# A change to a kernel

A Trainium2 kernel in raw Bass. Each change is traced through the code before it is run; then its result is given, and at the end why.

## The inputs

From the reference program:

~~~python
kernel_name = 'mk_decoder_preln_d1_seqx_r2_9893c3'
~~~

The reference program's inputs, by name, type and shape:

~~~text
x: float32 [8, 512, 512]
ctx_1024: float32 [8, 512, 512]
L0_attn_queries: float32 [4, 128, 512]
L0_attn_combiners: float32 [4, 512, 128]
L0_xattn_Wq: float32 [512, 512]
L0_xattn_bq: float32 [512]
L0_xattn_Wk: float32 [512, 512]
L0_xattn_bk: float32 [512]
L0_xattn_Wv: float32 [512, 512]
L0_xattn_bv: float32 [512]
L0_ffn_router_w: float32 [512, 16]
L0_ffn_router_b: float32 [16]
L0_ffn_w_gate: float32 [16, 512, 704]
L0_ffn_w_up: float32 [16, 512, 704]
L0_ffn_w_down: float32 [16, 704, 512]
L0_ffn_sw_gate: float32 [512, 704]
L0_ffn_sw_up: float32 [512, 704]
L0_ffn_sw_down: float32 [704, 512]
~~~

## The kernel

This version passes the check below. Parts that the changes do not touch are left out, as marked.

~~~python
from contextlib import ExitStack
import concourse.bass as bass
from concourse import mybir
F32 = mybir.dt.float32
F32R = mybir.dt.float32r
BF16 = mybir.dt.bfloat16
I32 = mybir.dt.int32
U32 = mybir.dt.uint32
U16 = mybir.dt.uint16
ALU = mybir.AluOpType
ACT = mybir.ActivationFunctionType
AX_X = mybir.AxisListType.X
P = 128
B, S, D = 8, 512, 512
NT = S // P
NC = D // P
H = NC
N = B * S
E, K, F = 16, 2, 704
CAP = -(-5 * N * K // (4 * E))
ET = CAP // P
NSLOT = E * ET
FC = -(-F // P)
FH = F - (FC - 1) * P
GU = 2 * (FC - 1) + 1
WC = GU + FC
PAD = CAP
EPS = 1e-5
SCALE = float(D) ** -0.5
BANKS = 8
ROWS = 98
XS = 3
def three_pass(pe, out, parts):
    last = None
    todo = []
    for lh, ll, rh, rl in parts:
        todo += [(lh, rh), (lh, rl), (ll, rh)]
    for i, (left, right) in enumerate(todo):
        last = pe.matmul(out, left, right, start=(i == 0), stop=(i == len(todo) - 1))
    return last
def build(nc, a):
    Y = nc.dram_tensor("tokens_normed", (N + PAD, 2 * D), U16, kind="Internal").ap()
    slots = nc.dram_tensor("slots", (E * CAP, 2), F32, kind="Internal").ap()
    with ExitStack() as ctx:
        def sb(name, shape, dt):
            return ctx.enter_context(nc.sbuf_tensor(name, shape, dt))
        base, _ = nc.bump_sbuf(ROWS * D * 4)
        placed = []
        def at(row, shape, dt=F32):
            placed.append(row)
            return nc.alloc_sbuf_tensor_at(f"buffer{len(placed)}", [P] + shape, dt, offset=base + int(row * D * 4))
        shared = {
# ... lines 53 to 55 left out
            "ps": [ctx.enter_context(nc.psum_tensor(f"ps{i}", [P, 512], F32)) for i in range(BANKS)],
# ... lines 57 to 59 left out
def phase1(nc, ctx, a, Y, shared, at):
    out = a["out"]
    ident, slot_list, slots = shared["ident"], shared["slot_list"], shared["slots"]
    ps = shared["ps"]
    def sb(name, shape, dt):
        return ctx.enter_context(nc.sbuf_tensor(name, shape, dt))
    def sem(name):
        return ctx.enter_context(nc.semaphore(name))
    BANK = {"Y1T": (0, 1, 2, 3), "V": (4, 5, 6, 7), "Q": (4, 5, 6, 7), "G": (1,), "YT": (2, 3, 4, 5),
            "T": (6, 7, 0, 1), "SC": (2, 3, 4, 5), "M": (7,), "PT": (0, 1, 2, 3), "A": (5, 6, 7, 0), "PV": (1, 2, 3, 4),
            "W": (5, 6, 7, 0), "KR": (4,), "QB": (2,), "LP": (6,), "LX": (7,), "X": (7,)}
    def bank_of(step, b, i=0):
        return ps[BANK[step][i]]
    s_mm = {k: ctx.enter_context(nc.semaphore(f"s_mm_{k}")) for k in BANK}
    s_ev = {k: ctx.enter_context(nc.semaphore(f"s_ev_{k}")) for k in BANK}
    def filled(eng, step, b, i=0):
        eng.wait_ge(s_mm[step], len(BANK[step]) * b + i + 1)
    def drained(eng, step, b, i=0):
        if 0 <= b < B:
            eng.wait_ge(s_ev[step], len(BANK[step]) * b + i + 1)
    WH, WL = at(22, [NC, D], F32R), at(26, [NC, D], F32R)
    VWH, VWL = at(30, [NC, D], F32R), at(34, [NC, D], F32R)
    QT = at(0, [H, H, P])
    CT = at(4, [H, H * P])
    key_row, bv_all = at(50, [D]), at(51, [D])
    rw = sb("rw", [P, NC, E], F32)
    rwp = sb("rwp", [P, NC, 2 * E], F32R)
    logits_T = sb("logits_T", [2 * E, S], F32)
    rb_all = sb("rb_all", [P, E], F32)
    bias_col = sb("bias_col", [P, 2 * NC], F32)
    qbias = sb("qbias", [P, 2 * NC + 1], F32)
    before = sb("before", [P, P], BF16)
# ... lines 92 to 100 left out
    G = at(12, [H * P])
    M = at(13, [H * P])
# ... lines 103 to 109 left out
    vh, vl = at(76, [NT, D], F32R), at(80, [NT, D], F32R)
# ... lines 111 to 113 left out
    def halves(b, t):
        return halves_last[t] if b == B - 1 else halves_rows[t % 2]
    def token_rows(first, odd, even, shape, dt=F32):
        parts = [at(row, shape, dt) for row in (first, odd, even)]
        return lambda b: parts[0 if b == 0 else 1 if b % 2 else 2]
# ... lines 119 to 122 left out
    def turned(b, t):
        return turned_rows[t] if b else turned_first[t]
    def token_halves(b, t):
        return tw(b)[:, :, t * P:(t + 1) * P].bitcast(U16).rearrange("p c (n two) -> p c n two", two=2)
# ... lines 127 to 145 left out
    s_w, s_small = sem("s_w"), sem("s_small")
# ... lines 147 to 153 left out
    s_vh = sem("s_vh")
# ... lines 155 to 167 left out
    s_cnt = sem("s_cnt")
    def sync(sp):
        def load_x(b):
            if b >= XS:
                sp.wait_ge(s_out, 16 * (b - XS + 1))
            sp.dma_start(x[b % XS][:], a["x"][b].rearrange("(t p) d -> p t d", p=P)).then_inc(s_x[b % XS], 16)
        for dst, src in ((bias_col[:, 0:NC], a["bq"].rearrange("(c p) -> p c", p=P)),
                         (bias_col[:, NC:2 * NC], a["bk"].rearrange("(c p) -> p c", p=P)),
                         (bv_all[:], a["bv"].partition_broadcast(P)),
                         (rb_all[:], a["rb"].partition_broadcast(P)),
                         (rw[:], a["rw"].rearrange("(c p) e -> p c e", p=P))):
            with nc.allow_non_contiguous_dma(reason="a few columns of biases"):
                sp.dma_start(dst, src).then_inc(s_small, 16)
        for j in range(NC):
            rows = slice(j * P, (j + 1) * P)
            sp.dma_start(wq_raw[:, j, :], a["WqT"][rows, :]).then_inc(s_wqk[j], 16)
            sp.dma_start(wk_raw[:, j, :], a["WkT"][rows, :]).then_inc(s_wqk[j], 16)
            if j == NC - 2:
                load_x(0)
        sp.dma_start(wv_raw[:], a["Wv"].rearrange("(c p) n -> p c n", p=P)).then_inc(s_wv, 16)
        sp.dma_start(CT[:], a["CT"]).then_inc(s_w, 16)
        sp.dma_start(QT[:], a["QT"]).then_inc(s_w, 16)
        def step(name, b):
            if name == "C":
                if b >= 1:
                    sp.wait_ge(s_cl, NC * b)
                sp.dma_start(craw[:], a["ctxT"][b].rearrange("(c p) k -> p c k", p=P)).then_inc(s_c, 16)
                if b == 0:
                    for first in range(1, XS):
                        load_x(first)
            if name == "TURN":
                if b == 0:
                    sp.wait_ge(s_out, 16 * (B - 1))
                    for stored in s_yout:
                        sp.wait_ge(stored, 16 * NT * (B - 1) // 2)
                for t in range(NT):
                    sp.dma_start_transpose(turned(b, t)[:], Y[b * S + t * P:b * S + (t + 1) * P, :])\
                        .then_inc(s_turn, 16)
            if name == "PV":
                rows = slice(b * S, (b + 1) * S)
                sp.wait_ge(s_base, NT * (b + 1))
                sp.wait_ge(s_out, 16 * b)
                sp.dma_start(out[rows, :].rearrange("(t p) d -> p t d", p=P), x[b % XS][:]).then_inc(s_out, 16)
                for t in range(NT):
                    sp.wait_ge(s_halves, NT * b + t + 1)
                    sp.dma_start(Y[b * S + t * P:b * S + (t + 1) * P, :],
                                 halves(b, t)[:].rearrange("p two d -> p (two d)")).then_inc(s_yout[t % 2], 16)
                if b + XS < B:
                    load_x(b + XS)
        return step
    def gpsimd(pool):
        n_pool = [0]
        def link(ins):
            n_pool[0] += 1
            ins.then_inc(s_pool, 1)
            pool.wait_ge(s_pool, n_pool[0])
# ... lines 224 to 235 left out
        for k in range(K):
            pool.iota(pairs[:, :, k, :, 0].bitcast(I32), [[S, B], [P, NT]], 0, 1).then_inc(s_const, 1)
        pool.memset(vh[:, 0, :].bitcast(F32), 0.0).then_inc(s_zero, 1)
        pool.wait_ge(s_zero, 1)
        for dst, dt in ((Y, U16), (out, F32)):
# ... lines 241 to 249 left out
        def step(name, b):
            if name == "C":
                if b >= 1:
                    filled(pool, "SC", b - 1, NT - 1)
                for c in range(NC):
                    pool.wait_ge(s_ch, NC * b + c + 1)
                    pool.tensor_tensor(cl[:, c, :], craw[:, c, :], ch[:, c, :].bitcast(F32),
                                       ALU.subtract).then_inc(s_cl, 1)
            if name == "PV":
                if b < B - 2:
                    pool.wait_ge(s_stat[0], b + 3)
                else:
                    drained(pool, "V", b + 1, NT - 1)
                for t in range(NT):
                    pool.wait_ge(s_y2, NT * b + t + 1)
                    pool.tensor_tensor(x[b % XS][:, t, :], x[b % XS][:, t, :], y2[:, t, :],
                                       ALU.add).then_inc(s_base, 1)
                if b == B - 1:
                    pool.wait_ge(s_ttop, NT)
                    pool.wait_ge(s_tlow, NT)
                for t in range(NT):
                    n = NT * b + t
                    if n >= 2:
                        pool.wait_ge(s_yout[t % 2], 16 * (n // 2))
                    words = y2[:, t, :].bitcast(U16).rearrange("p (d two) -> p d two", two=2)
                    for half in range(2):
                        last = pool.tensor_copy(halves(b, t)[:, half, :], words[:, :, 1 - half])
                    last.then_inc(s_halves, 1)
            if name == "LN1":
                for t in range(NT):
                    pool.wait_ge(s_y1, NT * b + t + 1)
                    pool.tensor_tensor(x[b % XS][:, t, :], x[b % XS][:, t, :], bv_all[:], ALU.add)\
                        .then_inc(s_xb, 1)
            if name == "SCATTER":
                pool.wait_ge(s_pair, 2 * (b + 1))
                if b == 0:
                    pool.wait_ge(s_fill, 16)
                for k in range(K):
                    for t in range(NT):
                        pool.indirect_dma_start(slots[:, :], bass.IndirectOffsetOnAxis(ap=slot_u[:, b, k, t:t + 1], axis=0),
                                                pairs[:, b, k, t, :], None, bounds_check=E * CAP - 1,
                                                oob_is_err=False).then_inc(s_scat, 16)
        return step
    def scalar(act):
        def copy(dst, src):
            return act.activation(dst, src, ACT.Copy)
        def normalise(k, dst, b, done):
            act.wait_ge(s_stat[k], b + 1)
            for t in range(NT):
                act.activation(dst[:, t, :], x[b % XS][:, t, :], ACT.Identity, bias=shift[k][:, t:t + 1],
                               scale=rstd[k][:, t:t + 1]).then_inc(done, 1)
        def normalise_x2(b):
            if b >= 1:
                act.wait_ge(s_halves, NT * b)
                act.wait_ge(s_base, NT * b)
            normalise(2, y2, b, s_y2)
        def step(name, b):
# ... lines 307 to 365 left out
            if name == "G":
                filled(act, "G", b)
                bank = bank_of("G", b, 0)
                copy(G[:], bank[:]).then_inc(s_ev["G"], 1)
                for c in range(NC):
                    filled(act, "YT", b, c)
                    bank = bank_of("YT", b, c)
                    copy(yT[:, c, :], bank[:]).then_inc(s_ev["YT"], 1)
            if name == "SC":
                for t in range(NT):
# ... lines 376 to 378 left out
                    act.activation(prob[:, t, :], bank[:], ACT.Exp, bias=nbias[:, t:t + 1],
                                         scale=SCALE, accum_out=rsum[:, t:t + 1]).then_inc(s_ev["SC"], 1)
            if name == "PT":
                for c in range(NT):
                    filled(act, "PT", b, c)
                    bank = bank_of("PT", b, c)
                    copy(ph[:, c, :], bank[:]).then_inc(s_ph, 1)
            if name == "C":
                act.wait_ge(s_c, 16 * (b + 1))
                if b >= 1:
                    filled(act, "SC", b - 1, NT - 1)
                for c in range(NC):
                    copy(ch[:, c, :], craw[:, c, :]).then_inc(s_ch, 1)
            if name == "V":
                for t in range(NT):
                    filled(act, "V", b, t)
                    bank = bank_of("V", b, t)
                    copy(vh[:, t, :], bank[:]).then_inc(s_vh, 1)
                    if t == 1 and b >= 1:
                        normalise_x2(b - 1)
        return step
    def vector(dve):
        n_dve = [0]
        def link(ins):
            n_dve[0] += 1
            ins.then_inc(s_dve, 1)
            dve.wait_ge(s_dve, n_dve[0])
        def inverse_deviation(k):
            link(dve.tensor_tensor(veps[:], mv[:, :, 1], eps_col[:].to_broadcast([P, NT]), ALU.add))
            link(dve.scalar_tensor_tensor(rstd[k][:].bitcast(I32), veps[:].bitcast(I32), 1, flip[:],
                                          ALU.logical_shift_right, ALU.bitwise_xor))
            link(dve.tensor_tensor(rstd[k][:].bitcast(I32), rstd[k][:].bitcast(I32), magic[:], ALU.add))
            for _ in range(3):
                link(dve.tensor_tensor(rt[:], rstd[k][:], rstd[k][:], ALU.mult))
                link(dve.scalar_tensor_tensor(rt[:], rt[:], -0.5, veps[:], ALU.mult, ALU.mult))
                link(dve.scalar_tensor_tensor(rstd[k][:], rt[:], 1.5, rstd[k][:], ALU.add, ALU.mult))
        def statistics(b, t):
            return dve.bn_stats(stats[:, t, :], x[b % XS][:, t, :])
        def deviations(k, b, used, counted=False):
            if not counted:
                for t in range(NT):
                    last = statistics(b, t)
                link(last)
            for t in range(NT):
                last = dve.bn_aggr(mv[:, t, :], stats[:, t, :])
            link(last)
            dve.wait_ge(used, NT * b)
            inverse_deviation(k)
            dve.scalar_tensor_tensor(shift[k][:], mv[:, :, 0], -1.0, rstd[k][:], ALU.mult, ALU.mult)\
                .then_inc(s_stat[k], 1)
        def key_row_ready(b):
            dve.wait_ge(s_y1, NT * (b + 1))
            if b >= 1:
                filled(dve, "PT", b - 1, NT - 1)
        def key_row_and_statistics(b, t):
            last = dve.tensor_tensor_reduce(krow_products[:, t, :], y[:, t, :], key_row[:], 1.0, 0.0,
                                            ALU.mult, ALU.add, krow[:, t:t + 1])
            if b + 1 < B:
                if t == 0:
                    dve.wait_ge(s_x[(b + 1) % XS], 16 * ((b + 1) // XS + 1))
                last = statistics(b + 1, t)
            if t == NT - 1:
                link(last)
        def key_row_bias():
            dve.tensor_tensor(krow[:], krow[:], qbias[:, 2 * NC:2 * NC + 1].to_broadcast([P, NT]), ALU.add)\
                .then_inc(s_krow, 1)
# ... lines 445 to 449 left out
        def step(name, b):
# ... lines 451 to 460 left out
            if name == "WV":
# ... lines 462 to 465 left out
                dve.wait_ge(s_rw, 1)
                dve.tensor_tensor(rwp[:, :, E:2 * E], rw[:], rwp[:, :, 0:E].bitcast(F32), ALU.subtract).then_inc(s_rw, 1)
            if name == "TOK":
                dve.wait_ge(s_turn, 16 * NT * (b + 1))
                for t in range(NT):
                    dve.tensor_copy(token_halves(b, t)[:, :, :, 0], turned(b, t)[:, NC:2 * NC, :]).then_inc(s_tlow, 1)
                for t in range(NT):
                    cols = slice(t * P, (t + 1) * P)
                    dve.wait_ge(s_th, NT * b + t + 1)
                    dve.tensor_tensor(tl(b)[:, :, cols], tw(b)[:, :, cols], th(b)[:, :, cols].bitcast(F32),
                                      ALU.subtract).then_inc(s_tl, 1)
            if name == "QB":
                filled(dve, "QB", 0)
                bank = bank_of("QB", b, 0)
                dve.tensor_copy(qbias[:], bank[:, 0:2 * NC + 1]).then_inc(s_ev["QB"], 1)
                drained(dve, "QB", 0)
            if name == "ST0":
# ... lines 483 to 490 left out
            if name == "A":
                for t in range(NT):
                    filled(dve, "A", b, t)
                    bank = bank_of("A", b, t)
                    dve.tensor_tensor(x[b % XS][:, t, :], bank[:], x[b % XS][:, t, :], ALU.add).then_inc(s_ev["A"], 1)
            if name == "LN1":
                drained(dve, "A", b, NT - 1)
                deviations(1, b, s_y1)
            if name == "V":
                if b >= 1:
                    key_row_ready(b)
                for t in range(NT):
                    if b >= 1:
                        key_row_and_statistics(b, t)
                    dve.wait_ge(s_vh, NT * b + t + 1)
                    bank = bank_of("V", b, t)
                    dve.tensor_tensor(vl[:, t, :], bank[:], vh[:, t, :].bitcast(F32), ALU.subtract)\
                        .then_inc(s_ev["V"], 1)
                if b >= 1:
                    key_row_bias()
            if name == "Y1T":
                for c in range(NC):
                    dve.wait_ge(s_y1h, NC * b + c + 1)
                    filled(dve, "Y1T", b, c)
                    bank = bank_of("Y1T", b, c)
                    dve.tensor_tensor(y1l[:, c, :], bank[:], y1h[:, c, :].bitcast(F32), ALU.subtract)\
                        .then_inc(s_ev["Y1T"], 1)
            if name == "Q":
                for c in range(NC):
# ... lines 520 to 522 left out
                    dve.scalar_tensor_tensor(ql[:, c, :], bank[:], qbias[:, 2 * c:2 * c + 1],
                                               qh[:, c, :].bitcast(F32), ALU.add, ALU.subtract)\
                        .then_inc(s_ev["Q"], 1)
            if name == "SC":
                dve.wait_ge(s_krow, b + 1)
                for t in range(NT):
# ... lines 529 to 532 left out
                    dve.tensor_scalar(nbias[:, t:t + 1], mr[:, t:t + 1], krow[:, t:t + 1], -SCALE,
                                      ALU.subtract, ALU.mult).then_inc(s_nb, 1)
            if name == "PT":
                for c in range(NT):
# ... lines 537 to 539 left out
                    dve.tensor_tensor(pl[:, c, :], bank[:], ph[:, c, :].bitcast(F32), ALU.subtract)\
                        .then_inc(s_ev["PT"], 1)
            if name == "PV":
                drained(dve, "SC", b, NT - 1)
# ... lines 544 to 605 left out
    def tensor(pe):
        def f32_group(out, pairs):
            for i, (left, right) in enumerate(pairs):
                last = pe.matmul(out, left, right, start=(i == 0), stop=(i == len(pairs) - 1))
            return last
        def transposes(step, b, src, c):
            for t in range(NT):
                last = pe.transpose(bank_of(step, b, c)[:, t * P:(t + 1) * P], src[:, t, c * P:(c + 1) * P],
                                    ident[:])
            last.then_inc(s_mm[step], 1)
        pe.wait_ge(s_const, 8)
        def step(name, b):
            if name == "INIT":
# ... lines 619 to 625 left out
                pe.wait_ge(s_bkb, 1)
                pe.wait_ge(s_small, 16 * 5)
                f32_group(bank_of("KR", b)[:], [(M[:, j * P:(j + 1) * P], wq_raw[:, j, :])
                                                for j in range(NC)]).then_inc(s_mm["KR"], 1)
# ... lines 630 to 637 left out
            if name == "V":
                if b == 0:
                    pe.wait_ge(s_wh, NC + 1)
                pe.wait_ge(s_cl, NC * (b + 1))
                drained(pe, "PV", b - 1, 3)
                drained(pe, "A", b, 2)
                for t in range(NT):
                    cols = slice(t * P, (t + 1) * P)
                    parts = [(ch[:, c, cols], cl[:, c, cols], VWH[:, c, :], VWL[:, c, :]) for c in range(NC)]
                    three_pass(pe, bank_of("V", b, t)[:], parts).then_inc(s_mm["V"], 1)
            if name == "Y1T":
                pe.wait_ge(s_y1, NT * (b + 1))
                if b == 0:
# ... lines 651 to 654 left out
                    transposes("Y1T", b, y, c)
            if name == "Q":
                drained(pe, "Y1T", b, NC - 1)
                if b == 0:
                    drained(pe, "W", 0, NC - 1)
                for c in range(NC):
                    drained(pe, "V", b, c)
                    cols = slice(c * P, (c + 1) * P)
                    parts = [(WH[:, j, cols], WL[:, j, cols], y1h[:, j, :], y1l[:, j, :]) for j in range(NC)]
                    three_pass(pe, bank_of("Q", b, c)[:], parts).then_inc(s_mm["Q"], 1)
            if name == "LP":
                pe.wait_ge(s_tl, NT * (b + 1))
                drained(pe, "LP", b - 1)
# ... lines 668 to 696 left out
                              start=True, stop=True).then_inc(s_mm["T"], 1)
            if name == "SC":
                drained(pe, "Q", b, NC - 1)
                drained(pe, "YT", b + 1, 3)
                for t in range(NT):
                    cols = slice(t * P, (t + 1) * P)
                    three_pass(pe, bank_of("SC", b, t)[:], [(qh[:, c, cols], ql[:, c, cols], ch[:, c, :], cl[:, c, :])
                                                            for c in range(NC)]).then_inc(s_mm["SC"], 1)
            if name == "X":
                pe.wait_ge(s_pick, b + 1)
                drained(pe, "LX", b)
                pe.wait_ge(s_cnt, b)
                for t in range(NT):
# ... lines 710 to 731 left out
                        cols = slice(h * P, (h + 1) * P)
                        last = pe.matmul(bank_of("A", b, t)[:, cols], yT[:, h, t * P:(t + 1) * P], M[:, cols],
                                         start=True, stop=True)
                    last.then_inc(s_mm["A"], 1)
            if name == "PV":
                drained(pe, "PT", b, NT - 1)
                for t in range(NT):
                    cols = slice(t * P, (t + 1) * P)
                    three_pass(pe, bank_of("PV", b, t)[:], [(ph[:, c, cols], pl[:, c, cols], vh[:, c, :], vl[:, c, :])
                                                            for c in range(NT)]).then_inc(s_mm["PV"], 1)
        return step
    return {"sync": sync, "gpsimd": gpsimd, "scalar": scalar, "vector": vector, "tensor": tensor,
            "filled": filled, "drained": drained, "s_cl": s_cl, "s_krow": s_krow, "s_xb": s_xb, "s_base": s_base,
            "s_yout": s_yout, "s_out": s_out, "s_scat": s_scat, "s_turn": s_turn, "s_ttop": s_ttop, "s_tlow": s_tlow,
            "s_tl": s_tl, "th": th, "tl": tl}
def phase2(nc, ctx, a, Y, shared, at, attn):
    out = a["out"]
    slot_list, slots = shared["slot_list"], shared["slots"]
    filled, drained = attn["filled"], attn["drained"]
    RING = 22
    RAW = 6
    TMP = 3
    TURN_AT = RAW + 4
    def sem(name):
        return ctx.enter_context(nc.semaphore(name))
    ps = shared["ps"]
    gate_bank = [ps[0], ps[2]]
    up_bank = [ps[1], ps[3]]
# ... lines 760 to 764 left out
    xp = [at(62 + t, [2 * NC, P], U16) for t in range(ET)]
    xh, xl, xw = at(52, [NC, CAP], F32R), at(84, [NC, CAP], F32R), at(84, [NC, CAP])
    hh, hl = at(68, [FC, CAP], F32R), at(75.5, [FC - 1, CAP], F32R)
    silu = [at(row, [512]) for row in (50, 67, 83)]
    ht = [at(row, [512]) for row in (96, 97, 51)]
    ost = at(89, [ET, D])
    s_raw = [sem(f"t_raw{i}") for i in range(RAW)]
    s_wh, s_wl = sem("t_wh"), sem("t_wl")
    s_xg, s_xp, s_xtop, s_xlow = sem("t_xg"), sem("t_xp"), sem("t_xtop"), sem("t_xlow")
    s_xh, s_xl = sem("t_xh"), sem("t_xl")
    s_gu, s_silu, s_ht, s_hh, s_hl = sem("t_gu"), sem("t_silu"), sem("t_ht"), sem("t_hh"), sem("t_hl")
    s_down, s_ost = sem("t_down"), sem("t_ost")
    s_list = sem("t_list")
    s_add = [sem(f"t_add{i}") for i in range(ET)]
    groups = [(0, g, NT, g == B - 1) for g in range(B)] + [(1 + e, e, ET, True) for e in range(E)]
    NG = len(groups)
    tiles_of = [tiles for _, _, tiles, _ in groups]
    tiles_before = [sum(tiles_of[:g]) for g in range(NG + 1)]
    gathered = [sum(tiles for job, _, tiles, _ in groups[:g] if job > 0) for g in range(NG + 1)]
    def cuts(g):
        n = tiles_of[g] * P
        return [(0, n)] if n <= 512 else [(0, n // 2), (n // 2, n // 2)]
    units = [(g, c, j) for g in range(NG) for c in range(FC) for j in range(len(cuts(g)))]
    unit_no = {u: n for n, u in enumerate(units)}
    n_chunks = (1 + E) * WC
    FIRST = RING - RAW
    ahead = {"V": [("WEIGHTS", (0, 2))], "Q": [("WEIGHTS", (2, 6)), ("TURN", 0)], "SC": [("WEIGHTS", (6, 8))],
             "PT": [("TOK", 0), ("WEIGHTS", (8, FIRST))]}
    order = []
    for i in range(-1, B):
        steps = [("Y1T", i), ("V", i), ("ST0", i + 1), ("LN0", i + 1), ("INIT", i + 1), ("Q", i), ("G", i + 1),
                 ("T", i + 1), ("WV", i + 1), ("QB", i + 1), ("SC", i), ("M", i + 1), ("PT", i),
                 ("C", i + 1), ("A", i + 1), ("LN1", i + 1), ("PV", i), ("LN2", i)]
        if i == -1:
            steps.remove(("C", 0))
            steps.insert(steps.index(("WV", 0)), ("C", 0))
            steps.append(("V", 0))
        if i == 0:
            steps.remove(("V", 0))
        for name, b in steps:
# ... lines 805 to 820 left out
    def ring_slot_free(eng, n):
        if n < 4:
            filled(eng, "A", B - 1, NT - 1)
        elif n < 6:
            eng.wait_ge(attn["s_cl"], NC * B)
        elif n < 8:
            eng.wait_ge(attn["s_out"], 16 * (B - 2))
        elif n < 16:
            filled(eng, "Q", B - 1, NC - 1)
        else:
            for stored in attn["s_yout"]:
                eng.wait_ge(stored, 16 * NT * B // 2)
            if n >= 17:
                eng.wait_ge(s_gu, unit_no[(0, FC - 1, 0)] + 1)
    def split_after(g, step):
        job, _, _, last = groups[g]
        if g == 0 and step == 3:
            return list(range(FIRST, WC))
        if g == 1 and step == 3:
            return list(range(WC, RING))
        if not last:
            return []
        done = range(GU, WC) if step == "down" else range(2 * step, min(2 * step + 2, GU))
        return [job * WC + i + RING for i in done if job * WC + i + RING < n_chunks]
    def wait_last_use(eng, n):
        job, i = divmod(n, WC)
        g = B - 1 + job
        if i < GU:
            eng.wait_ge(s_gu, unit_no[(g, i // 2, len(cuts(g)) - 1)] + 1)
        else:
            eng.wait_ge(s_down, tiles_before[g + 1])
    def adds_of(g, t):
        return sum(tiles > t for tiles in tiles_of[:g])
    def rows_of(c):
        return P if c < FC - 1 else FH
    def tail(g):
        after = tiles_of[g + 1] if g + 1 < NG and groups[g + 1][0] > 0 else 0
        for t in range(max(tiles_of[g], after)):
            if t < after:
                yield "x", g + 1, t
            if t < tiles_of[g]:
                yield "down", g, t
    def halves_of(t):
        return xw[:, :, t * P:(t + 1) * P].bitcast(U16).rearrange("p c (n two) -> p c n two", two=2)
    def expert_tokens_free(eng, g):
        eng.wait_ge(s_gu, unit_no[(g - 1, FC - 1, len(cuts(g - 1)) - 1)] + 1)
    def sync(sp):
        step = attn["sync"](sp)
        def turn_tokens(g):
            sp.wait_ge(s_xg, 16 * gathered[g + 1])
            if gathered[g]:
                sp.wait_ge(s_xtop, gathered[g])
                sp.wait_ge(s_xlow, gathered[g])
            for t in range(ET):
                sp.dma_start_transpose(xp[t][:], xn[:, t, :]).then_inc(s_xp, 16)
        def load_tokens(g):
            sp.wait_ge(attn["s_ttop"], NT * g)
            sp.wait_ge(attn["s_tlow"], NT * g)
            if g >= 2:
                sp.wait_ge(s_gu, unit_no[(g - 2, FC - 1, 0)] + 1)
            step("TURN", g)
        def load_weights(n):
            if n >= RAW:
                sp.wait_ge(s_wl, n - RAW + 1)
            elif n == 0:
                filled(sp, "M", B - 1)
            job, i = divmod(n, WC)
            sp.dma_start(wraw[n % RAW][:], a["wts"][job, :, i * D:(i + 1) * D]).then_inc(s_raw[n % RAW], 16)
# ... lines 889 to 896 left out
                step(name, b)
        for stored in attn["s_yout"]:
            sp.wait_ge(stored, 16 * NT * B // 2)
        sp.wait_ge(attn["s_out"], 16 * B)
        for g in range(1, B):
            load_tokens(g)
            if g == 3:
                for n in range(RING, RING + RAW):
                    load_weights(n)
        sp.wait_ge(attn["s_scat"], 16 * K * NT * B)
        sp.dma_start(slot_list[:].rearrange("p (e t) k -> p e (t k)", e=E),
                     slots.rearrange("(e p t) k -> p e (t k)", e=E, t=ET)).then_inc(s_list, 16)
        for n in range(RING, n_chunks):
# ... lines 910 to 915 left out
    def gpsimd(pool):
        step = attn["gpsimd"](pool)
        def split(n):
            pool.wait_ge(s_wh, n + 1)
            pool.tensor_tensor(wl[n % RING][:], wraw[n % RAW][:], wh[n % RING][:].bitcast(F32),
                               ALU.subtract).then_inc(s_wl, 1)
        def rows_at(e, t):
            return bass.IndirectOffsetOnAxis(ap=slot_list[:, e * ET + t, 0:1].bitcast(U32), axis=0)
        def gather(g):
            if g == B:
                pool.wait_ge(s_gu, unit_no[(B - 2, FC - 1, 0)] + 1)
            else:
                pool.wait_ge(s_xp, 16 * gathered[g])
            for t in range(ET):
                pool.indirect_dma_start(xn[:, t, :], None, Y[:, :], rows_at(groups[g][1], t),
                                        bounds_check=N + PAD - 1).then_inc(s_xg, 16)
# ... lines 932 to 937 left out
        for g, (job, part, tiles, last) in enumerate(groups):
            if g >= B and g + 1 < NG:
                gather(g + 1)
            for c in range(FC):
                for n in split_after(g, c):
                    split(n)
                if (g, c) in scatter_after:
                    step("SCATTER", scatter_after[g, c])
                if (g, c) == (B - 1, 1):
                    for stored in attn["s_yout"]:
                        pool.wait_ge(stored, 16 * NT * B // 2)
                    pool.wait_ge(s_list, 16)
                    gather(B)
            for t in range(tiles):
                pool.wait_ge(s_ost, tiles_before[g] + t + 1)
# ... lines 953 to 966 left out
    def scalar(act):
        step = attn["scalar"](act)
        def copy(dst, src):
            return act.activation(dst, src, ACT.Copy)
        def split(n):
            act.wait_ge(s_raw[n % RAW], 16 * (n // RAW + 1))
            if n >= RING:
                wait_last_use(act, n - RING)
            else:
                ring_slot_free(act, n)
            copy(wh[n % RING][:], wraw[n % RAW][:]).then_inc(s_wh, 1)
        def x_top(g, t):
            copy(halves_of(t)[:, :, :, 1], xp[t][:, 0:NC, :]).then_inc(s_xtop, 1)
        def x_hi(g, t):
            cols = slice(t * P, (t + 1) * P)
            n = gathered[g] + t
            act.wait_ge(s_xtop, n + 1)
            act.wait_ge(s_xlow, n + 1)
            copy(xh[:, :, cols], xw[:, :, cols]).then_inc(s_xh, 1)
        def h_hi(u):
            g, c, j = units[u]
            first, n = cuts(g)[j]
            act.wait_ge(s_ht, u + 1)
            copy(hh[0:rows_of(c), c, first:first + n], ht[u % TMP][0:rows_of(c), 0:n]).then_inc(s_hh, 1)
        for name, b in order:
            if name == "WEIGHTS":
                for n in range(*b):
                    split(n)
            elif name not in ("RAW",):
                step(name, b)
        act.wait_ge(attn["s_xb"], NT * B)
        for g in range(NG):
            for c in range(FC):
                for j, (first, n) in enumerate(cuts(g)):
                    u = unit_no[(g, c, j)]
                    if u >= TMP:
                        act.wait_ge(s_ht, u - TMP + 1)
                    act.wait_ge(s_gu, u + 1)
                    bank = gate_bank[u % 2] if c < FC - 1 else up_bank[u % 2]
# ... lines 1006 to 1028 left out
    def vector(dve):
        step = attn["vector"](dve)
        def x_low(g, t):
            dve.tensor_copy(halves_of(t)[:, :, :, 0], xp[t][:, NC:2 * NC, :]).then_inc(s_xlow, 1)
        def x_lo(g, t):
            n = gathered[g] + t
            dve.wait_ge(s_xh, n + 1)
            cols = slice(t * P, (t + 1) * P)
            dve.tensor_tensor(xl[:, :, cols], xw[:, :, cols], xh[:, :, cols].bitcast(F32), ALU.subtract)\
                .then_inc(s_xl, 1)
        def h_lo(u):
            g, c, j = units[u]
            first, n = cuts(g)[j]
            rows = rows_of(c)
            lo = hl[:, c] if c < FC - 1 else hh[FH:P, c]
            dve.wait_ge(s_hh, u + 1)
            dve.tensor_tensor(lo[:, first:first + n], ht[u % TMP][0:rows, 0:n],
                              hh[0:rows, c, first:first + n].bitcast(F32), ALU.subtract).then_inc(s_hl, 1)
        for name, b in order:
            if name not in ("RAW", "WEIGHTS"):
                step(name, b)
        for g, (job, part, _, _) in enumerate(groups):
            for c in range(FC):
                for j, (first, n) in enumerate(cuts(g)):
                    u = unit_no[(g, c, j)]
                    if u >= TMP:
                        dve.wait_ge(s_hl, u - TMP + 1)
                    dve.wait_ge(s_silu, u + 1)
                    rows = slice(0, P) if c < FC - 1 else slice(FH, 2 * FH)
                    dve.tensor_tensor(ht[u % TMP][0:rows_of(c), 0:n], up_bank[u % 2][rows, 0:n],
                                      silu[u % TMP][0:rows_of(c), 0:n], ALU.mult).then_inc(s_ht, 1)
                    if u > unit_no[(g, 0, 0)]:
                        h_lo(u - 1)
                    for name, b in router.get((g, c), []):
                        step(name, b)
            h_lo(u)
            for what, gx, t in tail(g):
                if what == "x":
                    if t == 0:
                        dve.wait_ge(s_xp, 16 * gathered[gx + 1])
                        expert_tokens_free(dve, gx)
                        x_low(gx, t)
                    if t + 1 < ET:
                        x_low(gx, t + 1)
                    x_lo(gx, t)
                    continue
                n = tiles_before[g] + t
                dve.wait_ge(s_down, n + 1)
                if n == 0:
                    dve.wait_ge(attn["s_out"], 16 * B)
                if adds_of(g, t):
                    dve.wait_ge(s_add[t], 16 * adds_of(g, t))
                if job == 0:
                    dve.tensor_copy(ost[:, t, :], down_bank[n % 2][:]).then_inc(s_ost, 1)
                else:
                    if n == tiles_before[B]:
                        dve.wait_ge(s_list, 16)
                    gate = slot_list[:, part * ET + t, 1:2]
                    dve.tensor_scalar(ost[:, t, :], down_bank[n % 2][:], gate, None, ALU.mult).then_inc(s_ost, 1)
    def tensor(pe):
        step = attn["tensor"](pe)
# ... lines 1090 to 1144 left out
def kernel(x, ctx_1024, L0_attn_queries, L0_attn_combiners, L0_xattn_Wq, L0_xattn_bq, L0_xattn_Wk, L0_xattn_bk,
# ... lines 1146 to 1150 left out
    def chunks(gate, up, down):
        j = gate.shape[0]
        full = (FC - 1) * P
        g = gate.reshape(j, NC, P, F)
        u = up.reshape(j, NC, P, F)
        pairs = np.stack([g[..., :full].reshape(j, NC, P, FC - 1, P), u[..., :full].reshape(j, NC, P, FC - 1, P)], 4)
        pairs = pairs.transpose(0, 2, 3, 4, 1, 5).reshape(j, P, (GU - 1) * D)
        mixed = np.concatenate([g[..., full:], u[..., full:]], 3).transpose(0, 2, 1, 3).reshape(j, P, D)
        d = np.concatenate([down, down[:, F - FH:]], 1).reshape(j, FC, P, D).transpose(0, 2, 1, 3)
        return np.concatenate([pairs, mixed, d.reshape(j, P, FC * D)], 2)
# ... lines 1161 to 1177 left out
    args = {k: nc.dram_tensor(f"in_{k}", v.shape, F32, kind="ExternalInput").ap() for k, v in arrays.items()}
    args["out"] = nc.dram_tensor("out_tokens", (N + PAD, D), F32, kind="ExternalOutput").ap()
# ... lines 1180 to 1183 left out
~~~

## The check

Each version is built for the chip and then run in the instruction-level simulator with its race detector on. The run must end, and the outputs must be finite and agree with the reference within bounds. A version can fail by a data race, a semaphore race, a deadlock, NaN or inf, wrong values, a read of memory that it has not written, or a refusal by the build. The simulator fills memory that was never written with NaN and refuses most reads of bytes that still belong to an earlier tile.

## Change 1, to the kernel above

~~~diff
--- before.py
+++ after.py
@@ -68,6 +68,11 @@
     BANK = {"Y1T": (0, 1, 2, 3), "V": (4, 5, 6, 7), "Q": (4, 5, 6, 7), "G": (1,), "YT": (2, 3, 4, 5),
             "T": (6, 7, 0, 1), "SC": (2, 3, 4, 5), "M": (7,), "PT": (0, 1, 2, 3), "A": (5, 6, 7, 0), "PV": (1, 2, 3, 4),
             "W": (5, 6, 7, 0), "KR": (4,), "QB": (2,), "LP": (6,), "LX": (7,), "X": (7,)}
+    LATE = {"V1": 1, "V2": 2, "V3": 3}
+    def value_tiles(name, b):
+        if name == "V":
+            return range(NT) if b < B - 1 else [0]
+        return [LATE[name]] if name in LATE else []
     def bank_of(step, b, i=0):
         return ps[BANK[step][i]]
     s_mm = {k: ctx.enter_context(nc.semaphore(f"s_mm_{k}")) for k in BANK}
@@ -171,17 +176,20 @@
             if b >= XS:
                 sp.wait_ge(s_out, 16 * (b - XS + 1))
             sp.dma_start(x[b % XS][:], a["x"][b].rearrange("(t p) d -> p t d", p=P)).then_inc(s_x[b % XS], 16)
-        for dst, src in ((bias_col[:, 0:NC], a["bq"].rearrange("(c p) -> p c", p=P)),
-                         (bias_col[:, NC:2 * NC], a["bk"].rearrange("(c p) -> p c", p=P)),
-                         (bv_all[:], a["bv"].partition_broadcast(P)),
-                         (rb_all[:], a["rb"].partition_broadcast(P)),
-                         (rw[:], a["rw"].rearrange("(c p) e -> p c e", p=P))):
-            with nc.allow_non_contiguous_dma(reason="a few columns of biases"):
-                sp.dma_start(dst, src).then_inc(s_small, 16)
+        def small_loads():
+            for dst, src in ((bias_col[:, 0:NC], a["bq"].rearrange("(c p) -> p c", p=P)),
+                             (bias_col[:, NC:2 * NC], a["bk"].rearrange("(c p) -> p c", p=P)),
+                             (bv_all[:], a["bv"].partition_broadcast(P)),
+                             (rb_all[:], a["rb"].partition_broadcast(P)),
+                             (rw[:], a["rw"].rearrange("(c p) e -> p c e", p=P))):
+                with nc.allow_non_contiguous_dma(reason="a few columns of biases"):
+                    sp.dma_start(dst, src).then_inc(s_small, 16)
         for j in range(NC):
             rows = slice(j * P, (j + 1) * P)
             sp.dma_start(wq_raw[:, j, :], a["WqT"][rows, :]).then_inc(s_wqk[j], 16)
             sp.dma_start(wk_raw[:, j, :], a["WkT"][rows, :]).then_inc(s_wqk[j], 16)
+            if j == 0:
+                small_loads()
             if j == NC - 2:
                 load_x(0)
         sp.dma_start(wv_raw[:], a["Wv"].rearrange("(c p) n -> p c n", p=P)).then_inc(s_wv, 16)
@@ -259,7 +267,7 @@
                 if b < B - 2:
                     pool.wait_ge(s_stat[0], b + 3)
                 else:
-                    drained(pool, "V", b + 1, NT - 1)
+                    drained(pool, "V", b + 1, 0)
                 for t in range(NT):
                     pool.wait_ge(s_y2, NT * b + t + 1)
                     pool.tensor_tensor(x[b % XS][:, t, :], x[b % XS][:, t, :], y2[:, t, :],
@@ -389,13 +397,12 @@
                     filled(act, "SC", b - 1, NT - 1)
                 for c in range(NC):
                     copy(ch[:, c, :], craw[:, c, :]).then_inc(s_ch, 1)
-            if name == "V":
-                for t in range(NT):
-                    filled(act, "V", b, t)
-                    bank = bank_of("V", b, t)
-                    copy(vh[:, t, :], bank[:]).then_inc(s_vh, 1)
-                    if t == 1 and b >= 1:
-                        normalise_x2(b - 1)
+            for t in value_tiles(name, b):
+                filled(act, "V", b, t)
+                bank = bank_of("V", b, t)
+                copy(vh[:, t, :], bank[:]).then_inc(s_vh, 1)
+                if t == (1 if b < B - 1 else 0) and b >= 1:
+                    normalise_x2(b - 1)
         return step
     def vector(dve):
         n_dve = [0]
@@ -496,18 +503,23 @@
             if name == "LN1":
                 drained(dve, "A", b, NT - 1)
                 deviations(1, b, s_y1)
+            def residual(t):
+                dve.wait_ge(s_vh, NT * b + t + 1)
+                bank = bank_of("V", b, t)
+                dve.tensor_tensor(vl[:, t, :], bank[:], vh[:, t, :].bitcast(F32), ALU.subtract)\
+                    .then_inc(s_ev["V"], 1)
             if name == "V":
                 if b >= 1:
                     key_row_ready(b)
                 for t in range(NT):
                     if b >= 1:
                         key_row_and_statistics(b, t)
-                    dve.wait_ge(s_vh, NT * b + t + 1)
-                    bank = bank_of("V", b, t)
-                    dve.tensor_tensor(vl[:, t, :], bank[:], vh[:, t, :].bitcast(F32), ALU.subtract)\
-                        .then_inc(s_ev["V"], 1)
+                    if t in value_tiles(name, b):
+                        residual(t)
                 if b >= 1:
                     key_row_bias()
+            if name in LATE:
+                residual(LATE[name])
             if name == "Y1T":
                 for c in range(NC):
                     dve.wait_ge(s_y1h, NC * b + c + 1)
@@ -641,7 +653,10 @@
                 pe.wait_ge(s_cl, NC * (b + 1))
                 drained(pe, "PV", b - 1, 3)
                 drained(pe, "A", b, 2)
-                for t in range(NT):
+            if name in LATE:
+                drained(pe, "Q", b, LATE[name])
+            if name == "V" or name in LATE:
+                for t in value_tiles(name, b):
                     cols = slice(t * P, (t + 1) * P)
                     parts = [(ch[:, c, cols], cl[:, c, cols], VWH[:, c, :], VWL[:, c, :]) for c in range(NC)]
                     three_pass(pe, bank_of("V", b, t)[:], parts).then_inc(s_mm["V"], 1)
@@ -658,7 +673,8 @@
                 if b == 0:
                     drained(pe, "W", 0, NC - 1)
                 for c in range(NC):
-                    drained(pe, "V", b, c)
+                    if b < B - 1 or c == 0:
+                        drained(pe, "V", b, c)
                     cols = slice(c * P, (c + 1) * P)
                     parts = [(WH[:, j, cols], WL[:, j, cols], y1h[:, j, :], y1l[:, j, :]) for j in range(NC)]
                     three_pass(pe, bank_of("Q", b, c)[:], parts).then_inc(s_mm["Q"], 1)
@@ -768,6 +784,9 @@
     silu = [at(row, [512]) for row in (50, 67, 83)]
     ht = [at(row, [512]) for row in (96, 97, 51)]
     ost = at(89, [ET, D])
+    IN_PSUM = [ps[6], ps[7]]
+    def product_of(u):
+        return IN_PSUM[u % 2] if units[u][0] >= B - 1 else ht[u % TMP]
     s_raw = [sem(f"t_raw{i}") for i in range(RAW)]
     s_wh, s_wl = sem("t_wh"), sem("t_wl")
     s_xg, s_xp, s_xtop, s_xlow = sem("t_xg"), sem("t_xp"), sem("t_xtop"), sem("t_xlow")
@@ -795,6 +814,9 @@
         steps = [("Y1T", i), ("V", i), ("ST0", i + 1), ("LN0", i + 1), ("INIT", i + 1), ("Q", i), ("G", i + 1),
                  ("T", i + 1), ("WV", i + 1), ("QB", i + 1), ("SC", i), ("M", i + 1), ("PT", i),
                  ("C", i + 1), ("A", i + 1), ("LN1", i + 1), ("PV", i), ("LN2", i)]
+        if i == B - 1:
+            steps = [("Y1T", i), ("V", i), ("Q", i), ("V1", i), ("SC", i), ("V2", i), ("PT", i), ("V3", i), ("PV", i),
+                     ("LN2", i)]
         if i == -1:
             steps.remove(("C", 0))
             steps.insert(steps.index(("WV", 0)), ("C", 0))
@@ -836,8 +858,8 @@
         job, _, _, last = groups[g]
         if g == 0 and step == 3:
             return list(range(FIRST, WC))
-        if g == 1 and step == 3:
-            return list(range(WC, RING))
+        if g == 3 and step in range(RING - WC):
+            return [WC + step]
         if not last:
             return []
         done = range(GU, WC) if step == "down" else range(2 * step, min(2 * step + 2, GU))
@@ -900,7 +922,7 @@
         sp.wait_ge(attn["s_out"], 16 * B)
         for g in range(1, B):
             load_tokens(g)
-            if g == 3:
+            if g == 5:
                 for n in range(RING, RING + RAW):
                     load_weights(n)
         sp.wait_ge(attn["s_scat"], 16 * K * NT * B)
@@ -943,7 +965,7 @@
                     split(n)
                 if (g, c) in scatter_after:
                     step("SCATTER", scatter_after[g, c])
-                if (g, c) == (B - 1, 1):
+                if (g, c) == (B - 1, 3):
                     for stored in attn["s_yout"]:
                         pool.wait_ge(stored, 16 * NT * B // 2)
                     pool.wait_ge(s_list, 16)
@@ -987,7 +1009,7 @@
             g, c, j = units[u]
             first, n = cuts(g)[j]
             act.wait_ge(s_ht, u + 1)
-            copy(hh[0:rows_of(c), c, first:first + n], ht[u % TMP][0:rows_of(c), 0:n]).then_inc(s_hh, 1)
+            copy(hh[0:rows_of(c), c, first:first + n], product_of(u)[0:rows_of(c), 0:n]).then_inc(s_hh, 1)
         for name, b in order:
             if name == "WEIGHTS":
                 for n in range(*b):
@@ -1042,7 +1064,7 @@
             rows = rows_of(c)
             lo = hl[:, c] if c < FC - 1 else hh[FH:P, c]
             dve.wait_ge(s_hh, u + 1)
-            dve.tensor_tensor(lo[:, first:first + n], ht[u % TMP][0:rows, 0:n],
+            dve.tensor_tensor(lo[:, first:first + n], product_of(u)[0:rows, 0:n],
                               hh[0:rows, c, first:first + n].bitcast(F32), ALU.subtract).then_inc(s_hl, 1)
         for name, b in order:
             if name not in ("RAW", "WEIGHTS"):
@@ -1051,17 +1073,19 @@
             for c in range(FC):
                 for j, (first, n) in enumerate(cuts(g)):
                     u = unit_no[(g, c, j)]
-                    if u >= TMP:
-                        dve.wait_ge(s_hl, u - TMP + 1)
+                    depth = len(IN_PSUM) if g >= B - 1 else TMP
+                    if u >= depth:
+                        dve.wait_ge(s_hl, u - depth + 1)
                     dve.wait_ge(s_silu, u + 1)
                     rows = slice(0, P) if c < FC - 1 else slice(FH, 2 * FH)
-                    dve.tensor_tensor(ht[u % TMP][0:rows_of(c), 0:n], up_bank[u % 2][rows, 0:n],
+                    dve.tensor_tensor(product_of(u)[0:rows_of(c), 0:n], up_bank[u % 2][rows, 0:n],
                                       silu[u % TMP][0:rows_of(c), 0:n], ALU.mult).then_inc(s_ht, 1)
                     if u > unit_no[(g, 0, 0)]:
                         h_lo(u - 1)
+                    if c == FC - 1 and j == len(cuts(g)) - 1:
+                        h_lo(u)
                     for name, b in router.get((g, c), []):
                         step(name, b)
-            h_lo(u)
             for what, gx, t in tail(g):
                 if what == "x":
                     if t == 0:
~~~

### Trace

1. Hunks in order, with B=8, NT=NC=4, FC=6, FH=64, CAP=640, ET=5.
 - LATE and `value_tiles`: V(7) shrinks to tile 0; V1, V2, V3 carry tiles 1, 2, 3.
 - sync: the five small loads (`s_small`) move behind the j=0 weight loads.
 - pool PV: for b>=6 it waits for V tile 0 rather than tile 3.
 - ACT V: loop over `value_tiles`; `normalise_x2(6)` follows t=0 when b=7.
 - DVE: `residual(t)` is a helper; the V steps and the LATE steps use it.
 - PE: V and LATE share one matmul body; LATE waits for Q tile t; Q(7) waits for V tile 0 only.
 - phase 2: `IN_PSUM` is ps[6], ps[7]; `product_of(u)` replaces `ht` for g>=7.
 - order: a separate list for i=7.
 - `split_after`: chunks 17..21 move from (1,3) to (3,0..4); `load_weights(22..27)` moves from g==3 to g==5; the gather of group 8 moves from (7,1) to (7,3).
 - DVE: depth 2 for g>=7; the last `h_lo(u)` moves inside the loop, ahead of the router steps.

2. Small loads. Is a partial count consumed? The printed wait is `pe.wait_ge(s_small, 16 * 5)`, which needs all five at 80. Their order and increments are unchanged. The printed waits are satisfied.

3. PE banks for V(7). V uses banks 4..7. Tile 0 goes to ps[4] behind `drained(pe, "PV", b - 1, 3)`, since PV tile 3 is ps[4]. Q(7) then writes ps[4] after V tile 0 drains, and ps[5..7] without a V wait. Their printed predecessors, A tiles 0..2 in banks 5, 6, 7, are covered by `drained(pe, "A", b, 2)`. V1 writes ps[5] after Q tile 1 drains, V2 ps[6] after tile 2, V3 ps[7] after tile 3. SC uses banks 2..5, and `drained(pe, "Q", b, NC - 1)` does not mention V1.

4. Does SC tile 3 in ps[5] collide with V1 in ps[5]? Order on PE is Q, V1, SC. SC(7) printed waits are `drained(pe, "Q", b, NC - 1)` and `drained(pe, "YT", b + 1, 3)`, and the latter is void because b+1=8. V1 needs ACT `copy(vh[:, 1, :], bank[:])` and DVE `residual(1)` to read ps[5]. SC tile 3 overwrites ps[5] with `start=True`, and no printed line makes PE wait for `s_ev["V"]` at 30. For earlier batches Q waited for V tile c, so the order was carried there; `if b < B - 1 or c == 0` removes it for the last batch. SC tiles 0..2 only give PE time; they do not order the banks. The SC body on PE is printed whole, so PE may write ps[5] while ACT or DVE reads it. That is a possible unordered pair and a bank conflict; the Trainium skill's PSUM page says that the hardware does not arbitrate two engines in one bank and quadrant.

5. PV(7) operands. The reads are `vh[:, c, :], vl[:, c, :]` for c=0..3, in every output tile. The only wait is `drained(pe, "PT", b, NT - 1)`, that is `s_ev["PT"]` >= 32. Who writes tile 3? ACT writes `vh[:, 3, :]` in V3, and DVE writes `vl[:, 3, :]` in `residual(3)`. DVE's order is Q, V1, SC, V2, PT, V3, PV, so its PT increments come before `residual(3)`. ACT's PT copies also precede its V3 copy. Reaching 32 on `s_ev["PT"]` therefore says nothing about V3.

6. Does another line carry that order? PE queues V3's matmuls, then PV. V3's matmuls raise `s_mm["V"]` to 32; ACT then copies ps[7] into `vh[:, 3, :]`; DVE waits `s_vh` >= 32 and writes `vl[:, 3, :]`, raising `s_ev["V"]` to 32. PE in PV has no wait on either count. In the old order V(7) ended before Q, whose `drained(pe, "V", b, 3)` supplied it. Tile 2 is safe: its residual is ahead of PT on the in-order DVE queue. For tile 3, PV's c=3 matmuls follow V3 by 36 matmuls, yet nothing orders them behind the two evacuations. This is an unordered SBUF write and read on every schedule.

7. Weight ring. V1..V3 read VWH and VWL (rows 30..37) after Q(7). `ring_slot_free` lets n in 8..15 go on `filled(eng, "Q", B - 1, NC - 1)`, and `ahead` attaches those splits to PT, before V3. Lines 760 to 764, which place `wh` and `wl`, are left out. Eight slots of two rows equal the 16 rows of WH..VWL, so an overlap is plausible but unproved. If they overlap, ACT and pool writes race with V3's reads too.

8. PV on pool now waits for V tile 0 of b+1. For b=6, `drained(pool, "V", 7, 0)` means 29. ACT issues `normalise_x2(6)` after its tile 0 copy and DVE statistics for batch 8 do not exist. Pool alters x[6%3]=x[0] and waits `s_y2`; no cycle shows: neither side waits for V1..V3.

9. `IN_PSUM`. DVE multiplies one PSUM input (`up_bank`) with SBUF `silu` into F32 PSUM; `h_lo` has one PSUM input and SBUF `hh`. Legal. With n<=512, one bank suffices. At u, `s_hl` >= u-1 proves `h_lo(u-2)` done, and that waited on `s_hh` >= u-1, so both readers left the bank. LP, LX and X also use ps[6] and ps[7]; whether the router for batch 7 reaches into group 7 lies in left-out lines.

10. The moved `h_lo(u)` waits for `s_hh` u+1, produced by ACT's `h_hi(u)`; ACT's placement of it against router steps is left out (1006 to 1028). For a 2-cut group, c=5, j=1: `h_lo(u-1)` then `h_lo(u)`, each once. Chunk counts: (3,0..4) yields 17..21 in order, and `load_weights(22..)` at g==5 keeps FIFO order; the printed lines hold no contradiction.

11. Forecast: a data race is to be expected. The firmest fault is PV(7) reading `vh[:, 3, :]` and `vl[:, 3, :]` with only a PT wait; SC over V1's ps[5] comes earlier in program order and is the same class. Both would be met before any deadlock possibility in phase 2, and wrong values would come only behind them.

Verdict before the run: it fails with a data race (chance of passing: 4 in 100).

### Result

The version failed with a data race.

~~~text
PsumBankConflict: PSUM bank conflict (core 0): PE WRITE(ps5) and the earlier Activation READ(ps5) both use PSUM bank 5, partitions 0-31, and nothing orders them: the earlier instruction is Activation instruction #369 and engine PE is only synchronized with Activation instructions through #364.
Prior Instruction I-3651 : ACT Activation wait:S[s_mm_V]>=30 out=[dt.float32r@buffer27_75_set+512:[[2048, 128], [1, 512]]] in=[dt.float32@ps5_set:[[512, 128], [1, 512]], 0, 1, 0] func=ActivationFunctionType.Copy  update:S[s_vh]++1
Current Instruction I-12848 :  PE Matmult out=[dt.float32@ps5_set:[[512, 128], [1, 512]]] in=[dt.float32r@buffer25_73_set:[[2048, 128], [1, 512]], dt.float32r@buffer18_66_set+384:[[2048, 128], [1, 128]]] start_tensor_calc=True stop_tensor_calc=False tile_size=(128, 128) tile_position=(0, 0) 
~~~

## Trying a fix

Step 4 found it: `s_mm_V` >= 30 is V1's ACT copy from ps5, offset +384 is SC tile 3. SC must await `s_ev["V"]` >= 30. Step 6's slip needs 32 before PV; step 7's likely overlap needs V3 filled.

~~~diff
--- before.py
+++ after.py
@@ -717,4 +717,6 @@
                 for t in range(NT):
                     cols = slice(t * P, (t + 1) * P)
+                    if t == NT - 1:
+                        drained(pe, "V", b, 1)
                     three_pass(pe, bank_of("SC", b, t)[:], [(qh[:, c, cols], ql[:, c, cols], ch[:, c, :], cl[:, c, :])
                                                             for c in range(NC)]).then_inc(s_mm["SC"], 1)
@@ -752,4 +754,5 @@
             if name == "PV":
                 drained(pe, "PT", b, NT - 1)
+                drained(pe, "V", b, NT - 1)
                 for t in range(NT):
                     cols = slice(t * P, (t + 1) * P)
@@ -849,5 +852,5 @@
             eng.wait_ge(attn["s_out"], 16 * (B - 2))
         elif n < 16:
-            filled(eng, "Q", B - 1, NC - 1)
+            filled(eng, "V", B - 1, NT - 1)
         else:
             for stored in attn["s_yout"]:
~~~

DVE's residual follows ACT's copy through `s_vh`, so 30 and 32 on `s_ev["V"]` cover both readers of ps5 and both writers of tile 3. V3 follows Q on PE, so the ring wait only tightens. No cycle shows, since V3's matmuls precede PV and need no ACT copy of PT. What remains is a second fault in left-out lines: token buffers over rows V3 still reads, or the router's ps6 and ps7 against `IN_PSUM`. Chance of passing: 72 in 100.

The patched version passed the check.

The pass is that of all three hunks together: SC tile 3 and PV(7) now follow V1's and V3's evacuations, which cures the fault; no hunk was tested alone, and nothing was run on a chip. The ring hunk rests on a guess at left-out placements. It makes all of chunks 8 to 15 wait for V3's matmuls, which some of them may not need, and gives up the overlap of their splits with V3's matmuls. The change's split of V(7) stays.

## Why change 1 failed

Before the change, Q's `drained(pe, "V", b, c)` proved every V bank evacuated before SC, and every value tile written before PV; `if b < B - 1 or c == 0` drops this for tiles 1..3 of the last batch. For SC tile 3, which overwrites V1's ps5, and for PV, which reads value tile 3, no other wait or queue order replaces it.

The Trainium skill's PSUM page supplies the deciding rule: the hardware does not arbitrate. Were the accesses to overlap on a chip, it would raise an error and corrupt data; were the write to come first, the value tile would be lost. The 36 matmuls of SC tiles 0..2 come in between but order nothing.

The trace in hindsight. The forecast was right. Step 4 decided it.

False: step 6, "PV's c=3 matmuls follow V3 by 36 matmuls". Each part gives three matmuls, so in PV's first output tile c=3 starts after 9; 36 is the count of SC tiles 0..2. Its conclusion stands. Step 1 is also false for b = 7: `drained` skips its wait when its batch is 8, so the pool PV wait on V tile 0 exists for b = 6 alone; nothing in the forecast rests on it.

The second fault, in steps 5 and 6 (PV over `vh[:, 3, :]` and `vl[:, 3, :]`), was not run alone; the patched version closes it with `drained(pe, "V", b, NT - 1)`.

Step 7 rests on left-out lines. The patched version makes chunks 8 to 15 wait for V3's matmuls, so its pass does not show whether the buffers overlap. Steps 9 and 10 left router and ACT placement open; the passing check showed no fault there.

To carry over. When a step is split and part of it moved behind its old consumer, list each bank and buffer it fills or reads and find the waits and queue order that keep the next writer or reader behind it; a dropped drain may have covered several later steps.
